# A change to a kernel

A Trainium2 kernel in raw Bass. Each change is traced through the code before it is run; then its result is given, and at the end why.

## The inputs

From the reference program:

~~~python
kernel_name = 'mk_prb_d2_jaxref_r8_1374e3'
~~~

The reference program's inputs, by name, type and shape:

~~~text
L0_attn_x: float32 [32, 256, 128]
L0_attn_W_qkv: float32 [128, 384]
L0_attn_W_out: float32 [128, 128]
L0_ffn_router_w: float32 [64, 128]
L0_ffn_e_bias: float32 [64]
L0_ffn_Wg: float32 [64, 128, 64]
L0_ffn_Wu: float32 [64, 128, 64]
L0_ffn_Wd: float32 [64, 64, 128]
L0_ffn_SWg: float32 [128, 128]
L0_ffn_SWu: float32 [128, 128]
L0_ffn_SWd: float32 [128, 128]
L1_attn_Wq: float32 [128, 128]
L1_attn_bq: float32 [128]
L1_attn_Wk: float32 [128, 128]
L1_attn_bk: float32 [128]
L1_attn_Wv: float32 [128, 128]
L1_attn_bv: float32 [128]
L1_attn_Wm1: float32 [256, 128]
L1_attn_bm1: float32 [128]
L1_attn_Wm2: float32 [128, 128]
L1_attn_bm2: float32 [128]
L1_attn_Wo: float32 [256, 128]
L1_attn_bo: float32 [128]
L1_ffn_gate_w: float32 [8, 128]
L1_ffn_w1: float32 [8, 256, 128]
L1_ffn_w2: float32 [8, 128, 256]
L1_ffn_w3: float32 [8, 256, 128]
~~~

## The kernel

This version passes the check below. Parts that the changes do not touch are left out, as marked.

~~~python
from contextlib import ExitStack
import concourse.bass as bass
import numpy as np
from concourse import mybir
FP32 = mybir.dt.float32
FP32R = mybir.dt.float32r
INT32 = mybir.dt.int32
ALU = mybir.AluOpType
ACT = mybir.ActivationFunctionType
AX = mybir.AxisListType.X
P = 128
SEQ = 256
TOKENS = 32 * SEQ
CHUNK = 512
ROWS = CHUNK // P
SEQS = CHUNK // SEQ
CHUNKS = TOKENS // CHUNK
HEADS, HEAD = 16, 8
ROPE_BASE = 500000.0
EXPERTS0, FF0, GROUPS0, TOP_GROUPS0, TOP0, SCALE0 = 64, 64, 8, 4, 8, 2.5
EXPERTS1, FF1, TOP1 = 8, 256, 2
WINDOW, TOP_KEYS = 4, 8
PAIRS0 = EXPERTS0 * FF0 // P
TILES0 = PAIRS0 + 1
HALVES1 = FF1 // P
PARTS1 = EXPERTS1 * HALVES1
FAR = -1.0e30
CHOSEN = -5.0e29
EPS_LN, EPS_DEN, EPS_W = 1e-5, 1e-6, 1e-20
KEYS = [(0, P), (P, SEQ)]
KEYCOLS = P + SEQ
STAGES_W = 4
RING = 4
LAG = 3
TILES_UNDER_XS, TILES_UNDER_XST, TILES_UNDER_WEIGHTS = 9, 15, 27
HBUFS = 4
COEF_TILES = 4
COEF_RING = 3
COEF_LOADS = PAIRS0 // COEF_TILES
TILES = CHUNKS * TILES0
SPARSE = CHUNKS - 1
SPARE1 = EXPERTS1 - 1
BLOCKS1 = TOP1 * SPARSE + SPARE1
REGION = SPARSE * CHUNK
SLOTS = EXPERTS1 * REGION + SPARE1 * CHUNK
SPARSE_UNITS = BLOCKS1 * HALVES1
UNITS1 = SPARSE_UNITS + PARTS1
STEPS = TILES + UNITS1 + 8
ROW1 = P + 2
COMBINE = UNITS1 - 3
COMBINED = STEPS - TILES - COMBINE
KEY0 = 1 << 17
BUFS1 = 5
XPLACES = 8
XBUFS = 3
YRING = 7
PROLOGUE_SPLITS = 22
SPLITS = TILES0 + PARTS1
ATTENTION0 = [(0, "kv0"), (1, "kv1"), (2, "kv2"), (3, "kv3"), (4, "k_rope"), (5, "q"), (6, "q_cos"), (6, "q_swap"), (7, "q_sin"), (8, "q_min"),
              (12, "feat_exp"), (13, "q_feat"), (14, "k_feat"), (16, "kvsum"), (17, "kvmask"), (18, "den"), (19, "den_inv"), (19, "num"),
              (20, "mix"), (21, "mixT")]
FINISH0 = [(3, "yT"), (4, "y_add")]
ROUTE0 = [(0, "stats0"), (2, "norm0"), (4, "xT0"), (5, "x_lo0"), (8, "logit0"), (12, "score_exp"), (13, "sigmoid0"), (16, "sigmoid1"),
          (18, "choice"), (18, "pair4"), (19, "pair2"), (20, "pair1"), (21, "gtop"), (22, "gstrike"), (23, "groups"), (24, "top8"),
          (25, "strike"), (26, "weigh"), (28, "coefT")]
ROUTE1 = [(5, "stats1"), (7, "norm1"), (8, "xT1"), (9, "x_lo1"), (10, "logit1"), (11, "top1"), (13, "gate_exp"), (23, "softmax"), (28, "select"),
          (30, "rank"), (31, "key"), (32, "first2"), (33, "slot"), (34, "send0"), (35, "send1"), (36, "send2"), (37, "send3"),
          (39, "send4"), (40, "send5"), (41, "send6"), (42, "send7")]
ROUTE1_LAST = [(5, "stats1"), (7, "norm1"), (8, "xT1"), (9, "x_lo1"), (10, "logit1"), (11, "top1"), (13, "gate_exp"), (14, "softmax"), (15, "select"),
               (17, "rank"), (18, "key"), (19, "first2"), (20, "slot"), (20, "table"), (21, "send0"), (21, "send1"), (22, "send2"), (22, "send3"),
               (23, "send4"), (23, "send5"), (24, "send6"), (24, "send7")]
ROUTE1_DENSE = [(5, "stats1"), (7, "norm1"), (8, "xT1"), (9, "x_lo1"), (10, "logit1"), (11, "top1"), (13, "gate_exp"), (23, "softmax"), (28, "select"),
                (30, "gates"), (33, "gatesT")]
ATTENTION1 = [(10, "q1"), (11, "k1"), (12, "s0"), (13, "s0_mask"), (13, "s1"), (14, "s1_mask"), (15, "top"), (16, "strike0"), (17, "strike1"),
              (18, "attend_exp"), (19, "v1"), (21, "sum0"), (22, "sum1"), (23, "p0"), (24, "p1"), (24, "near"), (25, "self"), (26, "mixa"),
              (26, "add1"), (27, "mixa_add"), (27, "add2"), (28, "add3"), (29, "add4"), (31, "mixl"), (32, "mixl_add")]
PREP1 = [(28, "w1"), (29, "fold"), (30, "fold_lo"), (31, "zero")]
FIRST_ROWS = [(-5, "xsT", 0), (-4, "xs_lo", 0), (-3, "xsT", 1), (-2, "xs_lo", 1)]
TAKES = {"xT0": "x_lo0", "logit0": "score_exp", "coefT": "coefT", "kv0": "kv0", "kv1": "kv1", "kv2": "kv2", "kv3": "kv3",
         "q": "q_cos", "q_swap": "q_sin", "kvsum": "kvmask", "den": "den_inv", "num": "mix", "mixT": "mixT", "yT": "y_add", "fold": "fold_lo",
         "xT1": "x_lo1", "logit1": "top1", "rank": "key", "q1": "q1", "k1": "k1", "s0": "s0_mask", "s1": "s1_mask", "v1": "v1", "p0": "p0",
         "p1": "p1", "near": "near", "self": "add4", "mixa": "mixa_add", "mixl": "mixl_add", "xsT": "xs_lo", "ysT": "ys",
         "gatesT": "gatesT"}
def make_plan():
    plan = [[] for _ in range(STEPS)]
    prologue = []
    n = 0
    for _, what in ROUTE0:
        prologue.append((what, 0))
        if n < PROLOGUE_SPLITS:
            prologue.append(("split", n))
            n += 1
    for g in range(TILES):
        c, j = divmod(g, TILES0)
        if n < SPLITS:
            plan[g].append(("split", n))
            n += 1
        steps = [(FINISH0, c - 1)] if c > 0 else []
        steps += [(ATTENTION0, c)]
        steps += [(ROUTE0, c + 1)] if c + 1 < CHUNKS else []
        steps += [(ROUTE1 if c < SPARSE else ROUTE1_LAST, c - 1), (ATTENTION1, c - 1)] if c > 0 else [(PREP1, 0)]
        plan[g] += [(what, c - 2) for at, what in ROUTE1 if at == j + TILES0 and c > 1]
        plan[g] += [(what, key) for table, key in steps for at, what in table if at == j]
    for at, what, key in FIRST_ROWS:
        plan[TILES + at].append((what, key))
    for u, steps in enumerate(plan[TILES:]):
        t, f = divmod(u, HALVES1)
        if f == 0 and 3 <= t < BLOCKS1 + 3:
            steps += [("ys", t - 3)] + [(f"put{r}", t - 3) for r in range(ROWS)]
        if t + 2 < BLOCKS1:
            steps.append(("xs_lo" if f else "xsT", t + 2))
        if f == 1 and 2 <= t < BLOCKS1 + 2:
            steps.append(("ysT", t - 2))
        steps += [(what, CHUNKS - 1) for table in (FINISH0, ROUTE1_DENSE, ATTENTION1) for at, what in table if at == u]
        steps += [("combine", c) for c in range(COMBINED) if u == COMBINE + c]
        steps += [(what, BLOCKS1) for at, what in ((3, "ysT"), (4, "last")) if u == UNITS1 - 1 + at]
    used, count, held, free = {}, [0, 0, 0], {}, [0, 1, 2]
    for g, steps in enumerate([prologue] + plan):
        for what, key in steps:
            if what in TAKES:
                assert free, (g - 1 - TILES, what, key, held)
                b = free.pop(0)
                used[what, key] = (b, count[b])
                count[b] += 1
                held.setdefault((TAKES[what], key), []).append(b)
            free += held.pop((what, key), [])
    return prologue, plan, used
def build_program(nc, x, ffn_w, att0_w, att0_f, att0_c, e_bias, att1_w, att1_f, att1_b, att1_c, common_c, out):
    ctx = ExitStack()
    with ctx:
        def sb(name, shape, dtype=FP32, within=ctx):
            return within.enter_context(nc.sbuf_tensor(name, [P] + list(shape), dtype))
        def sem(name):
            return ctx.enter_context(nc.semaphore(name))
        def dram(name, shape, dtype=FP32):
            return nc.dram_tensor(name, tuple(shape), dtype, kind="Internal").ap()
        slots_x = dram("slots_x", [SLOTS, ROW1])
        y_kept = dram("y_kept", [TOP1 * TOKENS + BLOCKS1 * CHUNK, P])
        x1_kept = dram("x1_kept", [CHUNKS, P, CHUNK])
        coef_kept = dram("coef_kept", [CHUNKS, EXPERTS0, CHUNK])
        gates_kept = dram("gates_kept", [EXPERTS1, CHUNK])
        w_kept = dram("w_kept", [PARTS1, P, 2 * 2 * P])
        xres = sb("xres", [RING, ROWS, P])
        xnT = sb("xnT", [2, 2, CHUNK], FP32R)
        xnT1 = sb("xnT1", [2, CHUNK], FP32R)
        coef = sb("coef", [ROWS, EXPERTS0])
        coefT = sb("coefT", [CHUNK])
        coef_b = sb("coef_b", [COEF_RING, COEF_TILES, CHUNK])
        silu_h = sb("silu_h", [HBUFS, CHUNK])
        yT = sb("yT", [CHUNK])
# ... lines 151 to 157 left out
        region0, steps16, upto8, numbers, row_of = (common[:, 3 * P + a:3 * P + b] for a, b in (
            (0, 8), (8, 24), (24, 88), (88, 88 + BLOCKS1), (88 + BLOCKS1, 88 + BLOCKS1 + ROWS)))
        w_out = sb("w_out", [P])
        stats = sb("stats", [2, ROWS, 6])
        mean_var = sb("mean_var", [2, ROWS, 2])
        rstd = sb("rstd", [2, ROWS])
        shift = sb("shift", [2, ROWS])
        minus_half = sb("minus_half", [ROWS])
        c0 = sb("att0_const", [P + 4 * SEQ + HEADS])
        same_head = c0[:, 0:P]
        cosq, sinq, cosk, sink = (c0[:, P + n * SEQ:P + (n + 1) * SEQ] for n in range(4))
        head_of = c0[:, P + 4 * SEQ:]
        w0 = sb("w0", [2, 4 * P + EXPERTS0], FP32R)
        bias0 = sb("bias0", [EXPERTS0])
        kf = sb("kf", [CHUNK])
        qf = sb("qf", [CHUNK])
# ... lines 174 to 176 left out
        kv = sb("kv", [SEQS, P + HEADS])
        den_inv = sb("den_inv", [ROWS * HEADS])
        score0 = sb("score0", [ROWS * EXPERTS0])
        sfc = sb("sfc", [ROWS * EXPERTS0])
# ... lines 181 to 188 left out
        wsum0 = sb("wsum0", [ROWS])
        causal = sb("causal", [KEYCOLS])
        w1 = sb("w1", [2, 5 * P + EXPERTS1], FP32R)
        w_local = sb("w_local", [P])
        b1 = sb("b1", [6])
        b_q, b_k, b_v, b_m1, b_m2, b_o = (b1[:, n:n + 1] for n in range(6))
        best1 = sb("best1", [ROWS, 8])
        top_neg = sb("top_neg", [ROWS])
        psum1 = sb("psum1", [ROWS])
        gate = sb("gate", [ROWS, EXPERTS1])
        gtop = sb("gtop", [ROWS, 8])
        gtwo = sb("gtwo", [ROWS, 8])
        gleft = sb("gleft", [ROWS, EXPERTS1])
# ... lines 202 to 222 left out
        w_split = sb("w_split", [2, 2, 2, P], FP32R, within=early)
        raw1 = sb("raw1", [5 * P + EXPERTS1], within=early)
        f1 = sb("f1", [3 * P], within=early)
        w_m2T, w_ol, w_og = (f1[:, n * P:(n + 1) * P] for n in range(3))
        early.close()
        qT = sb("qT", [CHUNK])
# ... lines 229 to 234 left out
        ffn0 = ExitStack()
        w_gu = sb("w_gu", [TILES0, 2, 2, P], FP32R, within=ffn0)
        w_dn = sb("w_dn", [TILES0, P], within=ffn0)
        ffn0.close()
        at_rows = ExitStack()
# ... lines 240 to 245 left out
        ys = sb("ys", [BUFS1, ROWS, P])
        x1_back = sb("x1_back", [SPARSE - 6, CHUNK])
        raw0 = silu_h[:, :, :].rearrange("p a b -> p (a b)")[:, 0:4 * P + EXPERTS0]
        def bank(name):
            return ctx.enter_context(nc.psum_tensor(name, [P, CHUNK], FP32))
# ... lines 251 to 253 left out
        ps_side = [bank("ps_side0"), bank("ps_side1"), bank("ps_side2")]
        x_in = [sem(f"x_in{n}") for n in range(RING)]
        w_in = [sem(f"w_in{n}") for n in range(STAGES_W)]
        common_in, raw0_in, c0_in, w_out_in, bias0_in, w_dn_in = (sem(n) for n in ("common_in", "raw0_in", "c0_in", "w_out_in", "bias0_in", "w_dn_in"))
        raw1_in, causal_in, f1_in, b1_in = (sem(n) for n in ("raw1_in", "causal_in", "f1_in", "b1_in"))
        w_kept_out = [sem("w_kept_out0"), sem("w_kept_out1")]
        zero_out, x1_out, gates_out, gates_in, x1_in, stored = (sem(n) for n in ("zero_out", "x1_out", "gates_out", "gates_in", "x1_in", "stored"))
# ... lines 261 to 266 left out
        dve_h1, dve_h = (sem(n) for n in ("dve_h1", "dve_h"))
        coef_out, coef_in = sem("coef_out"), [sem(f"coef_in{n}") for n in range(COEF_RING)]
        act_whi, dve_wlo = sem("act_whi"), sem("dve_wlo")
        side_done = [sem(f"side_done{n}") for n in range(3)]
# ... lines 271 to 283 left out
        dve_own = sem("dve_own")
        prologue, plan, used = make_plan()
        def done(what, key):
            b, n = used[what, key]
            return side_done[b], n + 1
        def read(what, key):
            b, n = used[what, key]
            return side_read[b], n + 1
        def wait_bank(eng, what, key):
            b, n = used[what, key]
            if n > 0:
                eng.wait_ge(side_read[b], n)
            return ps_side[b]
        def side_bank(what, key):
            return ps_side[used[what, key][0]]
        def f32(ap):
            return ap.bitcast(FP32)
        def seqs(ap):
            return ap.rearrange("p (s t) -> p s t", s=SEQS)
        def sent_all(eng, c):
            eng.wait_ge(sent[c % 2], 16 * TOP1 * ROWS * (c // 2 + 1))
        def x1_at(c):
            if c < SPARSE - 6:
                return x1_back[:, c]
            if c < SPARSE - 2:
                return coef_b[:, 2, c - SPARSE + 6]
            return (kf, qf)[c - SPARSE + 2][:, :]
        def by_row(ap):
            return ap.rearrange("p (r e) -> p r e", r=ROWS)
        def flat(ap):
            return ap.rearrange("p r d -> p (r d)")
        def tile_of(g):
            return divmod(g, TILES0)
        def scaled_before(g):
            if g >= TILES:
                return CHUNKS * PAIRS0 + max(g - TILES - SPARSE_UNITS, 0)
            c, j = tile_of(g)
            return c * PAIRS0 + j
        def dense(g):
            return TILES + SPARSE_UNITS <= g < TILES + UNITS1
        def scaled(g):
            return dense(g) or g < TILES and g % TILES0 < PAIRS0
        ffn1_w = ffn_w[TILES0:]
        x_rows = x.rearrange("(c r p) d -> c p r d", r=ROWS, p=P)
        out_rows = out.rearrange("(c r p) d -> c p r d", r=ROWS, p=P)
        y_rows = y_kept[0:TOP1 * TOKENS].rearrange("(k c p r) d -> c p k (r d)", k=TOP1, c=CHUNKS, p=P)
        place = [(s, at, width) for s in range(SEQS) for at, width in KEYS]
        MIX1 = [(2 * s + n, 2 * s + v, (s, k)) for s in range(SEQS) for n, v, k in ((0, 0, 0), (1, 0, 1), (1, 1, 2))]
        def sync(eng):
            def load_weights(n):
                eng.dma_start(w_raw[:, n % STAGES_W], ffn_w[n, :, 0:2 * P].rearrange("p (k d) -> p k d", k=2)).then_inc(w_in[n % STAGES_W], 16)
            def load_x(c):
                eng.dma_start(xres[:, c % RING], x_rows[c]).then_inc(x_in[c % RING], 16)
            def clear(c):
                if c == 0:
                    eng.wait_ge(pool_clear, 2)
                    eng.dma_start(slots_x[EXPERTS1 * REGION:].rearrange("(p m r) d -> p m (r d)", p=P, m=SPARE1),
                                  flat(empty).unsqueeze(1).to_broadcast([P, SPARE1, ROWS * ROW1])).then_inc(zero_out, 16)
                rows = slots_x[0:EXPERTS1 * REGION].rearrange("(e c p r) d -> c p e (r d)", e=EXPERTS1, c=SPARSE, p=P)[c]
                eng.wait_ge(zero_out, 16 * (c + 1))
                eng.dma_start(rows, flat(empty).unsqueeze(1).to_broadcast([P, EXPERTS1, ROWS * ROW1])).then_inc(zero_out, 16)
            load_x(0)
            eng.dma_start(common[:, :], common_c).then_inc(common_in, 16)
            eng.dma_start(raw0, att0_w).then_inc(raw0_in, 16)
            eng.dma_start(c0[:, :], att0_c).then_inc(c0_in, 16)
            eng.dma_start(w_out[:, :], att0_f).then_inc(w_out_in, 16)
            eng.dma_start(bias0[:, :], e_bias.partition_broadcast(P)).then_inc(bias0_in, 16)
            for n in range(STAGES_W):
                load_weights(n)
            eng.dma_start(w_dn[:, :], ffn_w[0:TILES0, :, 2 * P:].rearrange("n p d -> p n d")).then_inc(w_dn_in, 16)
            for c in range(1, RING):
                load_x(c)
            eng.dma_start(raw1[:, :], att1_w).then_inc(raw1_in, 16)
            eng.dma_start(causal[:, :], att1_c).then_inc(causal_in, 16)
            eng.dma_start(f1[:, :], att1_f).then_inc(f1_in, 16)
            eng.dma_start(b1[:, :], att1_b).then_inc(b1_in, 16)
            def keep_coef(c):
                eng.wait_ge(*read("coefT", c))
                eng.dma_start(coef_kept[c], coefT[0:EXPERTS0, :]).then_inc(coef_out, 16)
                eng.wait_ge(coef_out, 16 * (c + 1))
            def load_coef(c, k):
                q = c * COEF_LOADS + k
                if q >= COEF_RING:
                    eng.wait_ge(dve_h, COEF_TILES * (q - COEF_RING + 1))
                rows = coef_kept[c].rearrange("(t h) n -> h t n", h=2)
                for h in range(2):
                    eng.dma_start(coef_b[h * FF0:(h + 1) * FF0, q % COEF_RING],
                                  rows[h, k * COEF_TILES:(k + 1) * COEF_TILES].partition_broadcast(FF0)).then_inc(coef_in[q % COEF_RING], 16)
            loaded = 0
            early_splits = sum(what == "split" for what, _ in prologue)
            for n in range(SPLITS):
                eng.wait_ge(dve_wlo, n + 1)
                if n + STAGES_W < SPLITS:
                    load_weights(n + STAGES_W)
                if n >= TILES0:
                    k = n - TILES0
                    eng.dma_start(w_kept[k].rearrange("p (a b d) -> p a b d", a=2, b=2), f32(w_split[:, k % 2])).then_inc(w_kept_out[k % 2], 16)
                if n == early_splits - 1:
                    keep_coef(0)
                while n >= early_splits - 1 and loaded < COEF_LOADS and n - early_splits >= COEF_TILES * (loaded - COEF_RING + 1) + 1:
                    load_coef(0, loaded)
                    loaded += 1
            assert loaded == COEF_LOADS
            clear(0)
            def keep_x1(c):
                eng.wait_ge(*read("mixl", c))
                eng.dma_start(x1_kept[c], flat(xres[:, c % RING])).then_inc(x1_out, 16)
            def load_x1(c):
                eng.dma_start(x1_at(c), x1_kept[c]).then_inc(x1_in, 16)
            def load_y(c):
                if c >= YRING:
                    eng.wait_ge(dve_out, c - YRING + 1)
                eng.dma_start(y_back[:, c % YRING], y_rows[c]).then_inc(y_in[c % YRING], 16)
            def store_out(c):
                eng.wait_ge(dve_out, c + 1)
                eng.dma_start(out_rows[c], x1_at(c).rearrange("p (r d) -> p r d", r=ROWS)).then_inc(stored, 16)
            for c in range(1, CHUNKS):
                keep_coef(c)
                load_coef(c, 0)
                if c >= 2:
                    keep_x1(c - 2)
                    if c - 2 + RING < CHUNKS:
                        eng.wait_ge(x1_out, 16 * (c - 1))
                        load_x(c - 2 + RING)
                for k in range(1, COEF_LOADS):
                    load_coef(c, k)
                    if k == COEF_RING and c < SPARSE:
                        clear(c)
            eng.wait_ge(dve_table, 1)
            for k in range(2):
                eng.wait_ge(w_kept_out[k], 16 * PARTS1 // 2)
            eng.wait_ge(pe_up, (CHUNKS - 1) * TILES0 + TILES_UNDER_XS)
            sent_all(eng, SPARSE - 2)
            sent_all(eng, SPARSE - 1)
            load_rows(eng, 0)
            load_rows(eng, 1)
            eng.wait_ge(pe_up, (CHUNKS - 1) * TILES0 + TILES_UNDER_WEIGHTS)
            for t in range(BUFS1):
                load_weights1(eng, t)
                if t + 2 <= BUFS1:
                    load_rows(eng, t + 2)
            keep_x1(SPARSE - 1)
            for t in range(BLOCKS1 + EXPERTS1 - BUFS1):
                if t + BUFS1 + 1 < BLOCKS1:
                    load_rows(eng, t + BUFS1 + 1)
                load_weights1(eng, t + BUFS1)
                if t == 1:
                    eng.wait_ge(pe_down, TILES)
                    eng.wait_ge(dve_h, CHUNKS * PAIRS0)
                    eng.wait_ge(x1_out, 16 * SPARSE)
                if 1 <= t <= SPARSE:
                    load_x1(t - 1)
                if t == 19:
                    eng.wait_ge(*read("gatesT", CHUNKS - 1))
                    eng.dma_start(gates_kept, coefT[0:EXPERTS1, :]).then_inc(gates_out, 16)
                if t == 20:
                    eng.wait_ge(gates_out, 16)
                    for q in range(2):
                        eng.dma_start(coef_b[:, q], gates_kept[q * COEF_TILES:(q + 1) * COEF_TILES].partition_broadcast(P)).then_inc(gates_in, 16)
            eng.wait_ge(pe_up, TILES + SPARSE_UNITS)
            for b in range(XPLACES):
                eng.wait_ge(landed[b], 16 * ROWS * len(range(b, BLOCKS1, XPLACES)))
            for c in range(YRING):
                load_y(c)
            for c in range(SPARSE):
                store_out(c)
                if c + YRING < SPARSE:
                    load_y(c + YRING)
                if c == SPARSE - 4:
                    eng.wait_ge(dve_last, 1)
                    eng.dma_start(out_rows[CHUNKS - 1], xres[:, (CHUNKS - 1) % RING]).then_inc(stored, 16)
            eng.wait_ge(stored, 16 * CHUNKS)
        def load_rows(eng, t):
            if t >= XPLACES:
                eng.wait_ge(landed[t % XPLACES], 16 * ROWS * (t // XPLACES))
            row = eng.value_load(block_row[0:1, t:t + 1], min_val=0, max_val=SLOTS - CHUNK)
            eng.dma_start(flat(xs[:, t % XPLACES]), slots_x[bass.ds(row, CHUNK)].rearrange("(p r) d -> p (r d)", p=P)).then_inc(xs_in[t % XPLACES], 16)
        def load_weights1(eng, t):
            if t >= BUFS1:
                eng.wait_ge(pe_down, TILES + HALVES1 * (t - BUFS1 + 1))
            if t < BLOCKS1:
                part = eng.value_load(block_w[0:1, t:t + 1], min_val=0, max_val=PARTS1 - HALVES1)
                mine = bass.ds(part, HALVES1)
            else:
                mine = slice(HALVES1 * (t - BLOCKS1), HALVES1 * (t - BLOCKS1 + 1))
            eng.dma_start(f32(w_block[:, t % BUFS1]).rearrange("p h a b d -> p h (a b d)"),
                          w_kept[mine].rearrange("h p d -> p h d")).then_inc(wb_in[t % BUFS1], 16)
            eng.dma_start(w_down[:, t % BUFS1], ffn1_w[mine, :, 2 * P:].rearrange("h p d -> p h d")).then_inc(wd_in[t % BUFS1], 16)
        def tensor(eng):
            def mm3(dst, w, m, start=True, stop=True):
                eng.matmul(dst, w[0], m[0], start=start, stop=False)
                eng.matmul(dst, w[1], m[0], start=False, stop=False)
                return eng.matmul(dst, w[0], m[1], start=False, stop=stop)
            def halves(key):
                return xnT[:, key % 2, 0], xnT[:, key % 2, 1]
            def halves1():
                return xnT1[:, 0], xnT1[:, 1]
            def row(both, r):
                return tuple(h[:, r * P:(r + 1) * P] for h in both)
            def w0_part(lo, hi):
                return w0[:, 0, lo:hi], w0[:, 1, lo:hi]
            def w1_part(n):
                return w1[:, 0, n * P:(n + 1) * P], w1[:, 1, n * P:(n + 1) * P]
            def transposes(ps, rows, n=ROWS):
                for r in range(n):
                    ins = eng.transpose(ps[:, r * P:(r + 1) * P], rows[:, r * P:(r + 1) * P], ident)
                return ins
            def first_products(g):
                c, j = tile_of(g)
                gu = w_gu[:, j]
                eng.wait_ge(*read("xT0", c))
                if c == 0:
                    eng.wait_ge(dve_wlo, j + 1)
                if g >= 2:
                    eng.wait_ge(act_silu, g - 1)
                mm3(ps_gate[g % 2][:, :], (gu[:, 0, 0], gu[:, 0, 1]), halves(c)).then_inc(pe_gate)
                if g >= 2:
                    eng.wait_ge(dve_h1, g - 1)
                mm3(ps_up[g % 2][:, :], (gu[:, 1, 0], gu[:, 1, 1]), halves(c)).then_inc(pe_up)
            def h_ready(g):
                if scaled(g):
                    eng.wait_ge(dve_h, scaled_before(g) + 1)
                else:
                    eng.wait_ge(dve_h1, g + 1)
            def last_products(g):
                c, j = tile_of(g)
                last = j == TILES0 - 1
                if last:
                    eng.wait_ge(*read("mixT", c))
                    eng.wait_ge(w_out_in, 16)
                    eng.matmul(ps_y[:, :], w_out[:, :], mix_a[:, :], start=False, stop=False).then_inc(pe_mix)
                h_ready(g)
                if g == 0:
                    eng.wait_ge(w_dn_in, 16)
                if j == 0 and c > 0:
                    eng.wait_ge(act_y, c)
                eng.matmul(ps_y[:, :], w_dn[:, j], silu_h[:, g % HBUFS], start=j == 0, stop=last).then_inc(pe_down)
            def first_of_unit(u):
                g = TILES + u
                t, f = divmod(u, HALVES1)
                w = w_block[:, t % BUFS1, f]
                if dense(g):
                    xt = halves1()
                    eng.wait_ge(*read("xT1", CHUNKS - 1))
                else:
                    xt = xsT[:, t % XBUFS, 0], xsT[:, t % XBUFS, 1]
                    eng.wait_ge(*read("xsT", t))
# ... lines 531 to 535 left out
            def last_of_unit(u):
                g = TILES + u
                t, f = divmod(u, HALVES1)
                h_ready(g)
                eng.wait_ge(wd_in[t % BUFS1], 16 * (t // BUFS1 + 1))
                first, last = (u == SPARSE_UNITS, u == UNITS1 - 1) if dense(g) else (f == 0, f == HALVES1 - 1)
                if first:
                    eng.wait_ge(act_y, CHUNKS + t)
                eng.matmul(ps_y[:, :], w_down[:, t % BUFS1, f], silu_h[:, g % HBUFS], start=first, stop=last).then_inc(pe_down)
            def step(what, key):
                if what in TAKES:
                    ps = wait_bank(eng, what, key)
                    signal = side_done[used[what, key][0]]
                if what == "xT0":
                    eng.wait_ge(common_in, 16)
                    eng.wait_ge(act_norm[0], key + 1)
                    transposes(ps, rows0).then_inc(signal)
                elif what == "xT1":
# ... lines 554 to 556 left out
                    ins.then_inc(signal)
                elif what == "logit0":
                    eng.wait_ge(*read("xT0", key))
                    eng.wait_ge(dve_w0, 1)
                    for r in range(ROWS):
                        ins = mm3(ps[:, r * EXPERTS0:(r + 1) * EXPERTS0], row(halves(key), r), w0_part(4 * P, 4 * P + EXPERTS0))
                    ins.then_inc(signal)
                elif what == "coefT":
                    eng.wait_ge(coef_rows, key + 1)
                    for r in range(ROWS):
# ... lines 567 to 571 left out
                elif what in ("kv0", "kv1", "kv2", "kv3"):
                    eng.wait_ge(*read("xT0", key))
                    mm3(ps[:, 0:2 * P], row(halves(key), int(what[2])), w0_part(2 * P, 4 * P)).then_inc(signal)
                elif what == "q":
# ... lines 576 to 578 left out
                elif what == "kvsum":
                    eng.wait_ge(dve_const, 1)
                    eng.wait_ge(*read("kv3", key))
                    eng.wait_ge(*read("kv2", key))
                    eng.wait_ge(dve_kfeat, key + 1)
                    for s in range(SEQS):
# ... lines 585 to 588 left out
                elif what == "den":
                    eng.wait_ge(*read("kvsum", key))
                    eng.wait_ge(pool_qfeat, key + 1)
                    for r in range(ROWS):
# ... lines 593 to 601 left out
                elif what == "fold":
                    eng.wait_ge(dve_w1, 1)
                    eng.wait_ge(f1_in, 16)
                    eng.wait_ge(b1_in, 16)
                    eng.matmul(ps[:, 0:P], w_m2T, w_ol, start=True, stop=True)
                    eng.matmul(ps[:, P:2 * P], raw1[:, 2 * P:3 * P], w_og, start=True, stop=True)
# ... lines 608 to 688 left out
        def vector(eng):
            own = [0]
            def keep(ins):
                own[0] += 1
                ins.then_inc(dve_own)
            def wait_own():
                eng.wait_ge(dve_own, own[0])
            def times_coef(g):
                if scaled(g):
                    s = g % HBUFS
                    q, k = divmod(scaled_before(g), COEF_TILES)
                    eng.wait_ge(dve_h1, g + 1)
                    if dense(g):
                        eng.wait_ge(gates_in, 2 * 16)
                        q, k = divmod((g - TILES - SPARSE_UNITS) // HALVES1, COEF_TILES)
                    elif k == 0:
                        eng.wait_ge(coef_in[q % COEF_RING], 2 * 16 * (q // COEF_RING + 1))
                    eng.tensor_tensor(silu_h[:, s], coef_b[:, q % COEF_RING, k], silu_h[:, s], ALU.mult).then_inc(dve_h)
            def times_up(g):
                s = g % HBUFS
                eng.wait_ge(act_silu, g + 1)
                eng.wait_ge(pe_up, g + 1)
                eng.tensor_tensor(silu_h[:, s], ps_up[g % 2][:, :], silu_h[:, s], ALU.mult).then_inc(dve_h1)
            def layer_stats(layer, c):
                for r in range(ROWS):
                    ins = eng.bn_stats(stats[:, layer, r], xres[:, c % RING, r])
                keep(ins)
                wait_own()
                for r in range(ROWS):
                    ins = eng.bn_aggr(mean_var[:, layer, r], stats[:, layer, r])
                keep(ins)
                wait_own()
                eng.tensor_scalar(rstd[:, layer], mean_var[:, layer, :, 1], EPS_LN, None, ALU.add)
                eng.tensor_scalar(shift[:, layer], mean_var[:, layer, :, 0], -1.0, None, ALU.mult).then_inc(dve_var[layer])
            def step(what, key):
# ... lines 724 to 734 left out
                elif what == "stats0":
                    eng.wait_ge(x_in[c % RING], 16 * (c // RING + 1))
                    layer_stats(0, c)
                elif what == "stats1":
                    eng.wait_ge(*read("yT", c))
                    layer_stats(1, c)
                elif what == "x_lo0":
                    eng.wait_ge(act_xhi[0], c + 1)
                    eng.tensor_tensor(xnT[:, c % 2, 1], side_bank("xT0", c)[:, :], f32(xnT[:, c % 2, 0]), ALU.subtract).then_inc(read("xT0", c)[0])
                elif what == "x_lo1":
                    eng.wait_ge(act_xhi[1], c + 1)
                    eng.tensor_tensor(xnT1[:, 1], side_bank("xT1", c)[:, :], f32(xnT1[:, 0]), ALU.subtract).then_inc(read("xT1", c)[0])
                elif what == "sigmoid0":
                    eng.wait_ge(*read("logit0", c))
                    keep(eng.tensor_scalar(score0[:, :], score0[:, :], 1.0, None, ALU.add))
                    wait_own()
# ... lines 751 to 755 left out
                elif what == "choice":
                    eng.wait_ge(bias0_in, 16)
                    wait_own()
                    keep(eng.tensor_tensor(by_row(sfc[:, :]), by_row(score0[:, :]),
# ... lines 760 to 765 left out
                elif what == "pair2":
                    wait_own()
                    if c > 0:
                        eng.wait_ge(*done("coefT", c - 1))
                    eng.tensor_tensor(hi2[:, :, :], hi4[:, :, 0:2], hi4[:, :, 2:4], ALU.max)
                    eng.tensor_tensor(mi2[:, :, :], hi4[:, :, 0:2], hi4[:, :, 2:4], ALU.min)
# ... lines 772 to 826 left out
                elif what in ("kv0", "kv1", "kv2", "kv3"):
# ... lines 828 to 830 left out
                    if r == 0 and c == 0:
                        eng.wait_ge(c0_in, 16)
                    elif r == 0:
                        eng.wait_ge(*done("mixT", c - 1))
                    eng.tensor_tensor(kf[:, r * P:(r + 1) * P], ps[:, 0:P], cosk[:, half:half + P], ALU.mult)
                    k_in, sin_in, k_out = (ap.rearrange("p (h t d) -> p h t d", h=HEADS, t=2) for ap in (
# ... lines 837 to 844 left out
                elif what == "q_sin":
                    eng.wait_ge(*done("q_swap", c))
                    eng.wait_ge(pool_krope, c + 1)
                    eng.tensor_tensor(seqs(tmp0[:, :]), seqs(side_bank("q_swap", c)[:, :]), sinq.unsqueeze(1).to_broadcast([P, SEQS, SEQ]),
                                      ALU.mult).then_inc(read("q_swap", c)[0])
                elif what == "k_feat":
                    eng.wait_ge(act_kexp, c + 1)
                    eng.scalar_tensor_tensor(kf[:, :], kf[:, :], 0.0, k_low[:, :], ALU.max, ALU.add).then_inc(dve_kfeat)
                elif what == "kvmask":
                    ps = side_bank("kvsum", c)
                    by_key = ps[:, 0:SEQS * (P + 1)].rearrange("p (s d) -> p s d", s=SEQS)
                    eng.wait_ge(*done("kvsum", c))
                    eng.tensor_tensor(kv[:, :, 0:P], by_key[:, :, 0:P], same_head.unsqueeze(1).to_broadcast([P, SEQS, P]), ALU.mult)
                    for s in range(SEQS):
                        ins = eng.tensor_scalar(kv[:, s, P:], head_of, by_key[:, s, P:], None, ALU.mult)
                    ins.then_inc(read("kvsum", c)[0])
                elif what == "den_inv":
                    eng.wait_ge(*done("den", c))
                    eng.tensor_scalar(den_inv[:, :], side_bank("den", c)[:, 0:ROWS * HEADS], EPS_DEN, None, ALU.max).then_inc(read("den", c)[0])
                    eng.wait_ge(*read("den", c))
                    keep(eng.reciprocal(den_inv[:, :], den_inv[:, :]))
                elif what == "mix":
                    by_head = [P, ROWS * HEADS, HEAD]
                    eng.wait_ge(*done("num", c))
                    wait_own()
                    eng.tensor_tensor(mix_rows[:, :].rearrange("p (h d) -> p h d", d=HEAD), side_bank("num", c)[:, :].rearrange("p (h d) -> p h d", d=HEAD),
                                      den_inv[:, :].unsqueeze(2).to_broadcast(by_head), ALU.mult).then_inc(read("num", c)[0])
                    eng.wait_ge(*read("num", c))
                    eng.sem_inc(dve_mix, 1)
                elif what == "y_add":
                    eng.wait_ge(*done("yT", c))
                    eng.tensor_tensor(flat(xres[:, c % RING]), side_bank("yT", c)[:, :], flat(xres[:, c % RING]), ALU.add).then_inc(read("yT", c)[0])
                elif what == "w1":
                    eng.wait_ge(act_w1, 1)
                    eng.tensor_tensor(w1[:, 1], raw1[:, :], f32(w1[:, 0]), ALU.subtract).then_inc(dve_w1)
                elif what == "fold_lo":
                    ps = side_bank("fold", 0)
# ... lines 882 to 959 left out
                elif what in ("s0_mask", "s1_mask"):
# ... lines 961 to 964 left out
                    eng.wait_ge(*done(what[:2], c))
                    eng.wait_ge(causal_in, 16)
                    if c > 0:
                        eng.wait_ge(*done("mixa", c - 1))
                    eng.tensor_tensor(scores[:, s], side_bank(what[:2], c)[:, 0:KEYCOLS], causal[:, :], ALU.add).then_inc(read(what[:2], c)[0])
                elif what == "top":
                    eng.wait_ge(*read("s0", c))
# ... lines 972 to 991 left out
                elif what in ("add1", "add2", "add3", "add4"):
# ... lines 993 to 1003 left out
                    ins = eng.tensor_tensor(seqs(msg[:, slot]), seqs(side_bank("self", c)[:, :]), near[:, :, WINDOW - k:WINDOW - k + SEQ], ALU.add)
                    ins.then_inc(read("self", c)[0] if k == WINDOW else dve_add)
                elif what == "mixa_add":
                    ps = side_bank("mixa", c)
# ... lines 1008 to 1015 left out
                elif what == "mixl_add":
                    eng.wait_ge(*done("mixl", c))
                    eng.wait_ge(*read("mixa", c))
                    eng.tensor_tensor(flat(xres[:, c % RING]), side_bank("mixl", c)[:, :], flat(xres[:, c % RING]), ALU.add).then_inc(read("mixl", c)[0])
                elif what == "table":
                    by_block = [P, BLOCKS1, EXPERTS1]
                    eng.wait_ge(*read("rank", SPARSE - 1))
                    keep(eng.tensor_tensor(left[:, :], region0, left[:, :], ALU.subtract))
                    wait_own()
# ... lines 1025 to 1072 left out
            def combine(c):
                if c == 0:
                    eng.wait_ge(x1_in, 16 * SPARSE)
                eng.wait_ge(y_in[c % YRING], 16 * (c // YRING + 1))
                keep(eng.tensor_tensor(x1_at(c), y_back[:, c % YRING, 0], x1_at(c), ALU.add))
                wait_own()
                eng.tensor_tensor(x1_at(c), y_back[:, c % YRING, 1], x1_at(c), ALU.add).then_inc(dve_out)
# ... lines 1080 to 1098 left out
        def scalar(eng):
            def silu(g):
                s = g % HBUFS
                if g >= HBUFS:
                    eng.wait_ge(pe_down, g - HBUFS + 1)
                else:
                    eng.wait_ge(dve_w0, 1)
                eng.wait_ge(pe_gate, g + 1)
                eng.activation(silu_h[:, s], ps_gate[g % 2][:, :], ACT.Silu).then_inc(act_silu)
            def y_out(c):
                if c > 0:
                    eng.wait_ge(*done("yT", c - 1))
                eng.wait_ge(pe_down, (c + 1) * TILES0)
                eng.copy(yT[:, :], ps_y[:, :]).then_inc(act_y)
            def ys_out_of_bank(t):
                eng.wait_ge(*(done("ysT", t - 1) if t > 0 else done("yT", CHUNKS - 1)))
                eng.wait_ge(pe_down, TILES + (HALVES1 * (t + 1) if t < BLOCKS1 else UNITS1))
                eng.activation(yT[:, :], ps_y[:, :], ACT.Identity, bias=b_o).then_inc(act_y)
            def layer_norm(layer, c):
                rows = rows0[:, :].rearrange("p (r d) -> p r d", r=ROWS) if layer == 0 else rows1[:, c % 2, :, 0:P]
                eng.wait_ge(pool_rstd[layer], 2 * (c + 1))
                for r in range(ROWS):
                    ins = eng.activation(rows[:, r], xres[:, c % RING, r], ACT.Identity, bias=shift[:, layer, r:r + 1],
                                         scale=rstd[:, layer, r:r + 1])
                ins.then_inc(act_norm[layer])
            def step(what, key):
# ... lines 1125 to 1136 left out
                elif what == "norm0":
                    if c > 0:
                        eng.wait_ge(*done("xT0", c - 1))
                    layer_norm(0, c)
                elif what == "norm1":
# ... lines 1142 to 1146 left out
                elif what == "xT0":
                    eng.wait_ge(*done("xT0", c))
                    if c >= 2:
                        eng.wait_ge(pe_up, (c - 1) * TILES0)
                    eng.copy(xnT[:, c % 2, 0], side_bank("xT0", c)[:, :]).then_inc(act_xhi[0])
                elif what == "xT1":
                    eng.wait_ge(*done("xT1", c))
# ... lines 1154 to 1157 left out
                elif what == "score_exp":
                    eng.wait_ge(*done("logit0", c))
                    if c > 0:
                        eng.wait_ge(coef_rows, c)
                    eng.activation(score0[:, :], side_bank("logit0", c)[:, 0:ROWS * EXPERTS0], ACT.Exp, scale=-1.0).then_inc(read("logit0", c)[0])
                elif what == "coefT":
                    eng.wait_ge(*done("coefT", c))
                    if c > 0:
                        eng.wait_ge(coef_out, 16 * c)
                    eng.copy(coefT[0:EXPERTS0, :], side_bank("coefT", c)[0:EXPERTS0, :]).then_inc(read("coefT", c)[0])
                elif what in ("kv0", "kv1", "kv2", "kv3"):
                    r = int(what[2])
# ... lines 1170 to 1179 left out
                elif what == "mixT":
                    eng.wait_ge(*done("mixT", c))
                    eng.copy(mix_a[:, :], side_bank("mixT", c)[:, :]).then_inc(read("mixT", c)[0])
                elif what == "gatesT":
                    eng.wait_ge(*done("gatesT", c))
                    eng.wait_ge(coef_out, 16 * CHUNKS)
                    eng.copy(coefT[0:EXPERTS1, :], side_bank("gatesT", c)[0:EXPERTS1, :]).then_inc(read("gatesT", c)[0])
                elif what == "w1":
                    eng.wait_ge(raw1_in, 16)
                    eng.copy(w1[:, 0], raw1[:, :]).then_inc(act_w1)
                elif what == "fold":
                    ps = side_bank("fold", 0)
# ... lines 1192 to 1197 left out
                elif what == "q1":
                    eng.wait_ge(*done("q1", c))
                    if c == 0:
                        for k in range(2):
                            eng.wait_ge(w_kept_out[k], 16 * PARTS1 // 2)
                    eng.wait_ge(b1_in, 16)
                    eng.activation(qT[:, :], side_bank("q1", c)[:, :], ACT.Identity, bias=b_q).then_inc(read("q1", c)[0])
                elif what == "k1":
# ... lines 1206 to 1233 left out
                elif what == "xsT":
                    eng.wait_ge(*done("xsT", key))
                    if key < XBUFS:
                        eng.wait_ge(pe_up, (CHUNKS - 1) * TILES0 + TILES_UNDER_XST)
                    else:
                        eng.wait_ge(pe_up, TILES + HALVES1 * (key - XBUFS + 1))
# ... lines 1240 to 1257 left out
        def gpsimd(eng):
            def step(what, key, g=0):
# ... lines 1260 to 1276 left out
                elif what == "q_sin":
                    eng.wait_ge(*read("q", c))
                    eng.wait_ge(*read("q_swap", c))
                    eng.tensor_tensor(qf[:, :], qf[:, :], tmp0[:, :], ALU.add).then_inc(pool_qrope)
                elif what == "q_min":
# ... lines 1282 to 1327 left out
        def _(eng):
            sync(eng)
        @block.tensor
        def _(eng):
            tensor(eng)
        @block.vector
        def _(eng):
            vector(eng)
        @block.scalar
        def _(eng):
            scalar(eng)
        @block.gpsimd
        def _(eng):
            gpsimd(eng)
def shape_constants():
# ... lines 1343 to 1355 left out
    angle = np.tile(np.concatenate([freqs, freqs], 1), (1, HEADS))
# ... lines 1357 to 1366 left out
def kernel(**inputs):
# ... lines 1368 to 1371 left out
    common_c, att0_c, att1_c = shape_constants()
    pairs = EXPERTS0 * FF0 // P
    def paired(w):
        return w.reshape(pairs, 2, P, FF0).transpose(0, 2, 1, 3).reshape(pairs, P, P)
    tiles0 = cat([paired(a["L0_ffn_Wg"]), paired(a["L0_ffn_Wu"]), a["L0_ffn_Wd"].reshape(pairs, P, P)], 2)
    shared = cat([a["L0_ffn_SWg"], a["L0_ffn_SWu"], a["L0_ffn_SWd"]], 1)[None]
    def halves(w):
        return w.reshape(PARTS1, P, P).transpose(0, 2, 1)
    down1 = a["L1_ffn_w2"].reshape(EXPERTS1, P, 2, P).transpose(0, 2, 3, 1).reshape(PARTS1, P, P)
    tiles1 = cat([halves(a["L1_ffn_w1"]), halves(a["L1_ffn_w3"]), down1], 2)
    ffn_w = cat([tiles0, shared, tiles1], 0)
# ... lines 1383 to 1386 left out
    att1_w = cat([a["L1_attn_Wq"], a["L1_attn_Wk"], a["L1_attn_Wv"].T, wm1[:P], wm1[P:], a["L1_ffn_gate_w"].T], 1)
    att1_f = cat([a["L1_attn_Wm2"].T, wo[:P], wo[P:]], 1)
    att1_b = np.stack([a[f"L1_attn_{n}"] for n in ("bq", "bk", "bv", "bm1", "bm2", "bo")], 1)
# ... lines 1390 to 1396 left out
    args = [nc.dram_tensor(f"in_{k}", v.shape, mybir.dt.from_np(v.dtype), kind="ExternalInput").ap() for k, v in arrays.items()]
    out = nc.dram_tensor("out", (TOKENS, P), FP32, kind="ExternalOutput").ap()
# ... lines 1399 to 1402 left out
~~~

## The check

Each version is built for the chip and then run in the instruction-level simulator with its race detector on. The run must end, and the outputs must be finite and agree with the reference within bounds. A version can fail by a data race, a semaphore race, a deadlock, NaN or inf, wrong values, a read of memory that it has not written, or a refusal by the build. The simulator fills memory that was never written with NaN and refuses most reads of bytes that still belong to an earlier tile.

## Change 1, to the kernel above

~~~diff
--- before.py
+++ after.py
@@ -54,7 +54,6 @@
 XPLACES = 8
 XBUFS = 3
 YRING = 7
-PROLOGUE_SPLITS = 22
 SPLITS = TILES0 + PARTS1
 ATTENTION0 = [(0, "kv0"), (1, "kv1"), (2, "kv2"), (3, "kv3"), (4, "k_rope"), (5, "q"), (6, "q_cos"), (6, "q_swap"), (7, "q_sin"), (8, "q_min"),
               (12, "feat_exp"), (13, "q_feat"), (14, "k_feat"), (16, "kvsum"), (17, "kvmask"), (18, "den"), (19, "den_inv"), (19, "num"),
@@ -76,6 +75,11 @@
               (26, "add1"), (27, "mixa_add"), (27, "add2"), (28, "add3"), (29, "add4"), (31, "mixl"), (32, "mixl_add")]
 PREP1 = [(28, "w1"), (29, "fold"), (30, "fold_lo"), (31, "zero")]
 FIRST_ROWS = [(-5, "xsT", 0), (-4, "xs_lo", 0), (-3, "xsT", 1), (-2, "xs_lo", 1)]
+PROLOGUE = ["stats0", "norm0", "split", "xT0", "split", "x_lo0", "split", "logit0", "kv0", "kv1", "kv2", "split", "kv3", "score_exp", "split",
+            "sigmoid0", "k_rope", "q", "split", "sigmoid1", "q_cos", "q_swap", "choice", "q_sin", "q_min", "split", "pair4", "pair2", "split", "pair1",
+            "feat_exp", "split", "gtop", "q_feat", "split", "gstrike", "groups", "k_feat", "split", "top8", "kvsum", "split", "strike", "kvmask",
+            "split", "weigh", "coefT", "split", "den", "den_inv", "num", "mix", "mixT"]
+TWO_SPLITS = (1, 3, 6, 7, 9, 10, 11)
 TAKES = {"xT0": "x_lo0", "logit0": "score_exp", "coefT": "coefT", "kv0": "kv0", "kv1": "kv1", "kv2": "kv2", "kv3": "kv3",
          "q": "q_cos", "q_swap": "q_sin", "kvsum": "kvmask", "den": "den_inv", "num": "mix", "mixT": "mixT", "yT": "y_add", "fold": "fold_lo",
          "xT1": "x_lo1", "logit1": "top1", "rank": "key", "q1": "q1", "k1": "k1", "s0": "s0_mask", "s1": "s1_mask", "v1": "v1", "p0": "p0",
@@ -85,18 +89,20 @@
     plan = [[] for _ in range(STEPS)]
     prologue = []
     n = 0
-    for _, what in ROUTE0:
-        prologue.append((what, 0))
-        if n < PROLOGUE_SPLITS:
-            prologue.append(("split", n))
+    for what in PROLOGUE:
+        if what == "split":
+            prologue.append((what, n))
             n += 1
+        else:
+            prologue.append((what, 0))
     for g in range(TILES):
         c, j = divmod(g, TILES0)
-        if n < SPLITS:
-            plan[g].append(("split", n))
-            n += 1
+        for _ in range(2 if g in TWO_SPLITS else 1):
+            if n < SPLITS:
+                plan[g].append(("split", n))
+                n += 1
         steps = [(FINISH0, c - 1)] if c > 0 else []
-        steps += [(ATTENTION0, c)]
+        steps += [(ATTENTION0, c)] if c > 0 else []
         steps += [(ROUTE0, c + 1)] if c + 1 < CHUNKS else []
         steps += [(ROUTE1 if c < SPARSE else ROUTE1_LAST, c - 1), (ATTENTION1, c - 1)] if c > 0 else [(PREP1, 0)]
         plan[g] += [(what, c - 2) for at, what in ROUTE1 if at == j + TILES0 and c > 1]
@@ -345,18 +351,25 @@
             load_x(0)
             eng.dma_start(common[:, :], common_c).then_inc(common_in, 16)
             eng.dma_start(raw0, att0_w).then_inc(raw0_in, 16)
-            eng.dma_start(c0[:, :], att0_c).then_inc(c0_in, 16)
-            eng.dma_start(w_out[:, :], att0_f).then_inc(w_out_in, 16)
-            eng.dma_start(bias0[:, :], e_bias.partition_broadcast(P)).then_inc(bias0_in, 16)
             for n in range(STAGES_W):
                 load_weights(n)
-            eng.dma_start(w_dn[:, :], ffn_w[0:TILES0, :, 2 * P:].rearrange("n p d -> p n d")).then_inc(w_dn_in, 16)
-            for c in range(1, RING):
-                load_x(c)
-            eng.dma_start(raw1[:, :], att1_w).then_inc(raw1_in, 16)
-            eng.dma_start(causal[:, :], att1_c).then_inc(causal_in, 16)
-            eng.dma_start(f1[:, :], att1_f).then_inc(f1_in, 16)
-            eng.dma_start(b1[:, :], att1_b).then_inc(b1_in, 16)
+            eng.dma_start(c0[:, :], att0_c).then_inc(c0_in, 16)
+            eng.dma_start(bias0[:, :], e_bias.partition_broadcast(P)).then_inc(bias0_in, 16)
+            def load_rest(n):
+                if n == 3:
+                    eng.dma_start(w_out[:, :], att0_f).then_inc(w_out_in, 16)
+                    load_x(1)
+                elif n == 7:
+                    eng.dma_start(w_dn[:, :], ffn_w[0:TILES0, :, 2 * P:].rearrange("n p d -> p n d")).then_inc(w_dn_in, 16)
+                elif n == 16:
+                    eng.dma_start(raw1[:, :], att1_w).then_inc(raw1_in, 16)
+                    eng.dma_start(f1[:, :], att1_f).then_inc(f1_in, 16)
+                    eng.dma_start(b1[:, :], att1_b).then_inc(b1_in, 16)
+                elif n == 20:
+                    load_x(2)
+                elif n == 28:
+                    eng.dma_start(causal[:, :], att1_c).then_inc(causal_in, 16)
+                    load_x(3)
             def keep_coef(c):
                 eng.wait_ge(*read("coefT", c))
                 eng.dma_start(coef_kept[c], coefT[0:EXPERTS0, :]).then_inc(coef_out, 16)
@@ -371,20 +384,21 @@
                                   rows[h, k * COEF_TILES:(k + 1) * COEF_TILES].partition_broadcast(FF0)).then_inc(coef_in[q % COEF_RING], 16)
             loaded = 0
             early_splits = sum(what == "split" for what, _ in prologue)
+            tile_of_split = {key: g for g in range(TILES0) for what, key in plan[g] if what == "split"}
             for n in range(SPLITS):
                 eng.wait_ge(dve_wlo, n + 1)
                 if n + STAGES_W < SPLITS:
                     load_weights(n + STAGES_W)
+                load_rest(n)
                 if n >= TILES0:
                     k = n - TILES0
                     eng.dma_start(w_kept[k].rearrange("p (a b d) -> p a b d", a=2, b=2), f32(w_split[:, k % 2])).then_inc(w_kept_out[k % 2], 16)
                 if n == early_splits - 1:
                     keep_coef(0)
-                while n >= early_splits - 1 and loaded < COEF_LOADS and n - early_splits >= COEF_TILES * (loaded - COEF_RING + 1) + 1:
+                while n >= early_splits - 1 and loaded < COEF_LOADS and tile_of_split.get(n, 0) >= COEF_TILES * (loaded - COEF_RING + 1) + 1:
                     load_coef(0, loaded)
                     loaded += 1
             assert loaded == COEF_LOADS
-            clear(0)
             def keep_x1(c):
                 eng.wait_ge(*read("mixl", c))
                 eng.dma_start(x1_kept[c], flat(xres[:, c % RING])).then_inc(x1_out, 16)
@@ -407,7 +421,9 @@
                         load_x(c - 2 + RING)
                 for k in range(1, COEF_LOADS):
                     load_coef(c, k)
-                    if k == COEF_RING and c < SPARSE:
+                    if k == COEF_RING and c == 1:
+                        clear(0)
+                    if k == COEF_RING + (2 if c == 1 else 0) and c < SPARSE:
                         clear(c)
             eng.wait_ge(dve_table, 1)
             for k in range(2):
~~~

### Trace

1. Hunks, in order.
 - `PROLOGUE_SPLITS` is removed.
 - `PROLOGUE` and `TWO_SPLITS` are added. The prologue becomes an explicit list mixing ROUTE0, ATTENTION0 and splits for key 0.
 - `make_plan` builds the prologue from that list, puts two splits into seven tiles, and drops ATTENTION0 for c = 0 from the tiles. This moves the uses of `ps_side` and the counts of `side_done`/`side_read`.
 - sync start: weights are loaded before `c0` and `bias0`. `w_out`, `w_dn`, x 1 to 3, `raw1`, `f1`, `b1` and `causal` move into `load_rest(n)`.
 - The split loop calls `load_rest(n)`, and the `load_coef(0, ..)` condition uses `tile_of_split`.
 - `clear(0)` moves into chunk 1 at k = 3, and `clear(1)` to k = 5.

2. Is the list complete? ROUTE0 has 19 names, stats0 through coefT, and all occur in the same relative order. ATTENTION0 has 20 names, kv0 through mixT, also all present in order. Counting "split": 1 after norm0, 2 after xT0, 3 after x_lo0, 4 after kv2, 5 after score_exp, 6 after q, 7 after q_min, 8 after pair2, 9 after feat_exp, 10 after q_feat, 11 after k_feat, 12 after kvsum, 13 after kvmask, 14 after coefT. So `early_splits` = 14. Nothing is lost.

3. Does `assert free` hold, and are the bank counts consistent? Start with [0,1,2].
 - xT0 takes 0, and x_lo0 returns it: [1,2,0].
 - logit0 takes 1. kv0 takes 2 and returns it: [0,2]. kv1 takes 0, kv2 takes 2, kv3 takes 0: [2,0].
 - score_exp returns 1: [2,0,1]. q takes 2, q_cos returns it: [0,1,2]. q_swap takes 0, q_sin returns it: [1,2,0].
 - kvsum takes 1, kvmask returns it: [2,0,1]. coefT takes 2 and returns it: [0,1,2].
 - den takes 0, num takes 1, mixT takes 2. The end state is [0,1,2].

 No bank is short. Reuse is guarded by `eng.wait_ge(side_read[b], n)`; for example kvsum on bank 1 waits for one read, which score_exp makes. Chunk 0's tiles now hold fewer banks than before, and later chunks keep their contents, so the assert holds there too.

4. Could an engine wait for something later in the list? All engines walk the same order, if the left-out loops do so.
 - PE kv0 waits `read("xT0", 0)`, made at x_lo0, earlier.
 - kvsum waits the kv2 and kv3 reads and `dve_kfeat` (k_feat), both earlier.
 - den waits the kvsum read (kvmask) and `pool_qfeat`, both earlier.
 - Vector q_sin waits `pool_krope` from k_rope, earlier. Pool q_sin waits the q and q_swap reads; q_cos precedes it, and Vector's own q_sin supplies the second.
 - mix waits num, and mixT follows mix.

 One wait whose source is not visible is `eng.wait_ge(dve_const, 1)` in kvsum. The increment is in left-out lines. If it stood after Vector's prologue loop there would be a cycle, but no printed line places it there. This stays an open risk.

5. Does kv0 have its constants? Vector kv0 waits `c0_in` at key 0, and `choice` waits `bias0_in`. Both loads are issued before the split loop. `logit0` waits `dve_w0`, and kv0 follows it on PE, so `w0` is complete.

6. Do the new splits feed the tiles? g0: 14; g1: 15,16; g2: 17; g3: 18,19; g4: 20; g5: 21; g6: 22,23; g7: 24,25; g8: 26; g9: 27,28; g10: 29,30; g11: 31,32; g12: 33; ... g27: 48. SPLITS = 33 + 16 = 49, so all are placed. `first_products(g)` needs `dve_wlo` of g+1, and at tile g at least 14+g splits already stand ahead. The fold at 29 comes after the last split.

7. Does sync stall the split pipeline? At n = 13 it has issued weights 17, then waits coefT, which precedes split 13 in the list. The load condition is tile >= 4*(loaded-2)+1.
 - n = 13 maps to tile 0: loads 0 and 1.
 - n = 15 (tile 1): load 2.
 - n = 21 (tile 5): load 3 waits `dve_h` >= 4. Weights through 25 are out, which covers tiles 6 and 7. Products of tile 3 do not need split 26 (tile 8).
 - n = 27 (tile 9): load 4 waits `dve_h` >= 8 with weights through 31, which reach tile 11's first split. Tile 7's scaling would have to lag four tiles to close a cycle; HBUFS = 4 and LAG = 3 make that unlikely, though the vector loop is left out.
 - n = 34 (tile 13): load 5 waits 12. `w_kept` for k = 1 is issued before this wait, so the next blocked split is 37, at tile 16.
 - n = 38 (tile 17): load 6. n = 42 (tile 21): load 7.

 `assert loaded == COEF_LOADS` holds with 8. Load 3 serves tiles 12 to 15 and is issued at tile 5, so no consumer outruns it.

8. Do the delayed loads meet their readers? x1 at n = 3 precedes stats0 key 1 at g0, guarded by `x_in`. x2 at n = 20 (g4) precedes g33; x3 at n = 28 (g9). `w_dn` at n = 7 is awaited by `w_dn_in`, `w_out` by `w_out_in` at tile 32. raw1, f1 and b1 at n = 16 (g1) are awaited by `raw1_in`, `f1_in`, `b1_in` before w1 and fold at 28 and 29. `causal_in` is awaited at s0_mask. The Trainium skill warns that two DMAs on one queue are not ordered; each load has its own semaphore, and x uses one per slot, so the changed issue order carries no hidden dependence.

9. Is `clear(0)` late? It still waits `pool_clear` >= 2. `zero_out`: the spare clear gives 16, clear(0) waits 16 and reaches 32, clear(1) waits 32, clear(2) waits 48. clear(0) comes after load_coef(1,3): q = 11, `dve_h` >= 36, chunk 1 tile about 4. clear(1) follows q = 13, `dve_h` >= 44. The first send of key 0 is at 34 of ROUTE1, that is tile 1 of chunk 2, far later. The wait on `zero_out` before a send lies in left-out gpsimd lines; no printed line shows it gone.

10. Can ROUTE0(0) beside ATTENTION0(0) corrupt shared scratch? The printed buffers are separate: `score0`, `sfc` against `kf`, `qf`, `kv`, `den_inv`. `wait_own` covers everything kept so far, so interleaving only widens it. `xnT` slot 0 serves both as a reader. For c = 1, kv0 waits `done("mixT", 0)`, whose count comes from the new plan, and key 1's xT0 writes slot 1. Any alias in the left-out declarations cannot be judged.

11. Weighing. No printed line produces a race, a cycle or a short bank. The riskiest new access is kvsum in the prologue, closed by the read waits of kv2/kv3 and `dve_kfeat`, with `dve_const` unseen. The sync wait at n = 27 is next, with tile 7 scaled before split 32 is needed. The forecast is that the version passes; a deadlock is the likeliest way to be wrong.

Verdict before the run: it passes the check (chance of passing: 77 in 100).

### Result

The version passed the check. It also gave the right result on a Trainium2 chip.

## Why change 1 passed

A near version deadlocked:

~~~text
DeadlockException: Deadlock detected!
simulate(): machine quiescent with 24 timeline(s) still parked — deadlock:
  Core 0: ACT waits for SP, SP waits for DVE, DVE waits for ACT.
  Core 0: ACT is stuck at I-20022 (TensorCopy, kernel.py:1146): w_in0 (Sem104) is 128 and 
~~~

From that version to this one:

~~~diff
--- before.py
+++ after.py
@@ -385,4 +385,5 @@
             loaded = 0
             early_splits = sum(what == "split" for what, _ in prologue)
+            tile_of_split = {key: g for g in range(TILES0) for what, key in plan[g] if what == "split"}
             for n in range(SPLITS):
                 eng.wait_ge(dve_wlo, n + 1)
@@ -395,5 +396,5 @@
                 if n == early_splits - 1:
                     keep_coef(0)
-                while n >= early_splits - 1 and loaded < COEF_LOADS and n - early_splits >= COEF_TILES * (loaded - COEF_RING + 1) + 1:
+                while n >= early_splits - 1 and loaded < COEF_LOADS and tile_of_split.get(n, 0) >= COEF_TILES * (loaded - COEF_RING + 1) + 1:
                     load_coef(0, loaded)
                     loaded += 1
~~~

The easiest place to break is sync's wait in `load_coef`, because the same queue also feeds the weights for later splits. `TWO_SPLITS` makes splits run ahead of tiles, so `n - early_splits` no longer equals the tile. The new line maps each split to its tile through `tile_of_split`.

In the near version, load 5 is reached at n = 27, since 27 - 14 = 13, although split 27 sits in tile 9. It waits for `dve_h` >= 12, the scaling of tile 11. Weights are then out only through 31, and split 32 belongs to tile 11. The message fits: `w_in0` at 128 is eight loads, splits 0 to 28 in steps of four, so ACT is likely waiting for 32. SP waits for DVE, DVE waits for ACT, and ACT waits for SP.

With the map, load 5 waits until n = 34 (tile 13). At n = 27 only load 4 is issued, and it needs `dve_h` >= 8, tile 7, four tiles behind the first missing weights.

The starting kernel had 19 prologue splits and one split per tile, so there the subtraction was the tile itself. The rule comes from the code: a wait on the weight queue must need no tile whose splits still lack weights. The message confirms it.

The trace in hindsight. The forecast was right. Step 7 decided it: it ran the loads by tile, giving n = 27 for load 4 and n = 34 for load 5, and found no cycle. It did not compute what the old subtraction would have done, but its numbers hold on recount. 

Step 7's "unlikely" for tile 7 rested on the unprinted vector loop; the result settles it for the simulator. The run also settles step 4's doubt over `dve_const`, step 9's unseen wait before the sends, and step 10's possible aliases, all on left-out lines.

To carry over. When a change alters how many preparation steps each tile holds, recompute every throttle that derives a tile from a step count. Then check that each wait on the feeding queue needs only tiles whose weights that queue has already issued.
